# A change to a kernel

A Trainium2 kernel in raw Bass for eight cores. Each change is traced through the code before it is run; then its result is given, and at the end why.

## The inputs

From the reference program:

~~~python
kernel_name = 'mk_metaformer_d1_conv_nchw384_0df0a3'
~~~

The reference program's inputs, by name, type and shape, before any split over the cores:

~~~text
x: float32 [8, 384, 32, 32]
L0_conv_qkv_w: float32 [384, 1152]
L0_conv_qkv_b: float32 [1152]
L0_conv_proj_w: float32 [384, 384]
L0_conv_proj_b: float32 [384]
L0_conv_mlp_w1: float32 [2, 192]
L0_conv_mlp_b1: float32 [192]
L0_conv_mlp_w2: float32 [192, 8]
L0_conv_mlp_b2: float32 [8]
L0_ffn_W1: float32 [1536, 384]
L0_ffn_b1: float32 [1536]
L0_ffn_W2: float32 [384, 1536]
L0_ffn_b2: float32 [384]
~~~

## The kernel

This version passes the check below. Parts that the changes do not touch are left out, as marked.

~~~python
from contextlib import ExitStack
import concourse.bass as bass
from concourse import mybir
F32 = mybir.dt.float32
F16 = mybir.dt.float16
ALU = mybir.AluOpType
ACT = mybir.ActivationFunctionType
AX_X = mybir.AxisListType.X
P = 128
B, C, HT, WD = 8, 384, 32, 32
CORES = B
N = HT * WD
KC = C // P
HEADS = 8
D = C // HEADS
PAIRS = HEADS // 2
SEAT = P // 2
NT = N // P
RT = P // WD
HALF = N // 2
HT2 = NT // 2
MLP = max(32, C // 2)
MH = MLP // 2
FF = 4 * C
FK = FF // P
QB, QEPS = 128.0, 1e-5
CLIP = QB - QEPS
GROUPS = 5
FB = (B // GROUPS) * GROUPS
G1, G2 = FF // GROUPS, C // GROUPS
WS = 16.0
SCALE = D ** -0.5 / (WS * WS)
CS = 2048.0
PITCH = 2 * HT
PTS = 2 * HT * PITCH
ROW = (HT + NT * RT - RT - 1) * PITCH + WD
TCH = PTS // HALF
TDY = HALF // PITCH
RING = 3
QBUF = PAIRS
POOL_TILE = 4
KEEP = 6
AHEAD = 2
Z = 5
UNITS = 2 * PAIRS
QH, QL, KH, KL = range(4)
FOLD = C // 2
BLOCK = 4
FOLD_TO = FOLD // 16
LOT = 6
LOTS = [[(0, r + n, c) for n in range(LOT)] for r in range(0, FK, LOT) for c in range(KC)]
LOTS += [[(1, r, c + n) for n in range(LOT // KC) for r in range(KC)] for c in range(0, FK, LOT // KC)]
SIGNS = (FK, FF // HALF * KC)
LOTS1 = sum(lot[0][0] == 0 for lot in LOTS)
LAST = UNITS - 1
BESIDE = {
    (1, 1): [("sums", 0)],
    (1, 3): [("ot", 0)],
    (1, 5): [("rb", 0)],
    (1, 7): [("parts", 0)],
    (2, 0): [("qk", 0, 3)],
    (2, 1): [("sums", 1)],
    (2, 3): [("qk", 1, 3)],
    (2, 4): [("free",)],
    (2, 6): [("ot", 1), ("load", 0)],
    (2, 7): [("rb", 1)],
    (3, 0): [("parts", 1)],
    (3, 1): [("sums", 2)],
    (3, 4): [("ot", 2)],
    (3, 5): [("fold", 0, 0)],
    (3, 6): [("rb", 2), ("fold", 0, 1)],
    (3, 7): [("fold", 0, 2)],
    (4, 0): [("parts", 2)],
    (4, 1): [("sums", 3)],
    (4, 2): [("rsum", 0)],
    (4, 3): [("gsum", 0), ("sign", 0, 0), ("sign", 0, 1)],
    (4, 4): [("ot", 3), ("sign", 0, 2), ("sign", 0, 3)],
    (4, 5): [("rb", 3), ("sign", 0, 4), ("sign", 0, 5)],
    (4, 6): [("parts", 3), ("sign", 0, 6), ("sign", 0, 7)],
    (4, 7): [("sign", 0, 8), ("sign", 0, 9)],
    (5, 0): [("sign", 0, 10), ("sign", 0, 11), ("load", 1)],
    (5, 1): [("sums", 4), ("load", 2)],
    (5, 2): [("lot", 0)],
    (5, 3): [("lot", 1)],
    (5, 4): [("lot", 2)],
    (5, 5): [("lot", 3), ("fold", 1, 0)],
    (5, 6): [("lot", 4), ("fold", 1, 1)],
    (5, 7): [("ot", 4), ("lot", 5), ("fold", 1, 2)],
    (6, 0): [("lift",)],
    (6, 1): [("rb", 4), ("sums", 5)],
    (6, 2): [("rsum", 1), ("gsum", 1), ("sign", 1, 0), ("sign", 1, 1), ("sign", 1, 2)],
    (6, 3): [("parts", 4), ("ot", 5), ("sign", 1, 3)],
    (6, 4): [("sign", 1, 4), ("sign", 1, 5), ("sign", 1, 6)],
    (6, 5): [("rb", 5), ("sign", 1, 7)],
    (6, 6): [("sign", 1, 8)],
    (6, 7): [("parts", 5)],
    (7, 0): [("split",)],
    (7, 1): [("sums", 6), ("lot", 6)],
    (7, 2): [("ot", 6), ("lot", 7)],
    (7, 3): [("rb", 6), ("lot", 8)],
    (7, 4): [("parts", 6), ("lot", 9)],
    (7, 5): [("proj", 0, 0), ("lot", 10)],
    (7, 6): [("proj", 1, 0), ("lot", 11)],
    (7, 7): [("proj", 2, 0)],
}
def attention_steps():
    maxima = [("m", u, n) for u in range(UNITS) for n in range(NT)]
    out = [("qk", 0, 0), ("qk", 1, 0), ("v", 0), ("v", 1), ("qk", 0, 1), ("v", 2), ("m", 0, 0), ("m", 0, 1), ("qk", 1, 1),
           ("m", 0, 2), ("m", 0, 3), ("v", 3), ("m", 0, 4), ("m", 0, 5), ("qk", 0, 2), ("m", 0, 6), ("m", 0, 7),
           ("qk", 1, 2), ("ct", 0), ("m", 1, 0), ("m", 1, 1)]
    for u in range(UNITS):
        for j in range(NT):
            out += [("s", u, j)]
            last = u * NT + j - 2
            if last >= 0:
                out += [("pv", *divmod(last, NT))]
            n = (u + 1) * NT + j + AHEAD
            if n % 2 == 0:
                out += maxima[n:n + 2]
            if j == NT - AHEAD - 1 and u + 1 < UNITS:
                out += [("ct", u + 1)]
            out += BESIDE.get((u, j), [])
    return out
def tail_steps():
    out = [("pv", 7, 6), ("xs", 1, 0), ("pv", 7, 7), ("sums", 7), ("early", 0, 1), ("ot", 7), ("mean", 1, 0),
           ("sq", 1, 0), ("early", 1, 1), ("rb", 7), ("parts", 7), ("var", 1, 0), ("proj", 0, 1),
           ("proj", 1, 1), ("rstd", 1, 0), ("proj", 2, 1)]
    between = {0: [("xs", 1, 1)], 3: [("mean", 1, 1), ("sq", 1, 1)], 7: [("var", 1, 1)], 9: [("rstd", 1, 1)]}
    for o in range(FK):
        out += between.get(o, []) + [("f1", o, 0)]
    out += [("f1", o, 1) for o in range(FK)]
    return out
FIRST = [("mean", 0, 0), ("mean", 0, 1), ("var", 0, 0), ("var", 0, 1), ("rstd", 0, 0), ("rstd", 0, 1)]
LATE = [("gam", 0)] + [("f2", m, f) for f in range(2) for m in range(KC)] + [("gam", 1)]
STEPS = attention_steps() + tail_steps()
OUTS = [(m, f) for f in range(2) for m in range(KC)]
SHARED_OUTS = (2, 4)
OWN_OUTS = (0, 1, 3, 5)
FINISH = (("above", 0), ("above", 1), ("below", 0), ("both", 2), ("below", 1), ("above", 3), ("both", 4), ("below", 3),
          ("above", 5), ("below", 5))
BESIDE_BANK = ("ct", "rb", "gsum", "lot")
SIDE = RING + 1
WITHOUT_TILE = ("parts", "lift", "split", "pv", "sums", "sign", "load", "free", "fold", "rsum", "xs", "sq")
def ring_places():
    places, uses, count = {}, [0] * (RING + 2), [0, 0]
    for step in FIRST + STEPS + LATE:
        if step[0] in WITHOUT_TILE or step[0] == "ot" and step[1] < LAST or step in places:
            continue
        small = step in (("ot", LAST), ("rb", LAST)) or step[0] in ("mean", "var", "rstd") and step[1] == 1
        beside = step[0] in BESIDE_BANK and not small
        slot = RING + count[1] % 2 if small else SIDE if beside else count[0] % RING
        places[step] = (slot, uses[slot])
        if step[0] == "early":
            places[("proj", *step[1:])] = places[step]
        uses[slot] += 1
        if not beside:
            count[small] += 1
    return places
PLACE = ring_places()
def metaformer(nc, x, qkv_w, qkv_b, proj_w, proj_b, mlp_w1, mlp_b1, mlp_w2, mlp_b2, W1, b1, W2, b2, live_in, out):
    x_v = x.rearrange("(k p) h w -> p k (h w)", p=P)
    out_v = out.rearrange("(k p) h w -> p k (h w)", p=P)
    tab = nc.dram_tensor("tab", (HEADS, PTS), F32, kind="Internal").ap()
    es = ExitStack()
    def sbuf(name, shape, dt=F32):
        return es.enter_context(nc.sbuf_tensor(name, shape, dt))
    def sem(name):
        return es.enter_context(nc.semaphore(name))
    with es:
        program(nc, sbuf, sem, es, x_v, out_v, tab, qkv_w, qkv_b, proj_w, proj_b, mlp_w1, mlp_b1, mlp_w2, mlp_b2,
                W1, b1, W2, b2, live_in)
def program(nc, sbuf, sem, es, x_v, out_v, tab, qkv_w, qkv_b, proj_w, proj_b, mlp_w1, mlp_b1, mlp_w2, mlp_b2,
            W1, b1, W2, b2, live_in):
    ident, mean_w = (sbuf(n, [P, P]) for n in ("ident", "mean_w"))
    idh = sbuf("idh", [P, P], F16)
# ... lines 176 to 179 left out
    bias = sbuf("bias", [P, 2, 2, ROW])
    room = sbuf("room", [P, 7680])
    qk = sbuf("qk", [P, QBUF, 4, N], F16)
    v = sbuf("v", [P, NT, HEADS, SEAT])
    zp = sbuf("zp", [P, Z, 2, HALF])
    xo = sbuf("xo", [P, PAIRS, N])
    quot = sbuf("quot", [P, HALF])
    bv = quot[:, 0:C]
    std, rstd = (sbuf(n, [P, NT]) for n in ("std", "rstd"))
    cm = sbuf("cm", [P, 2, 2 * HT2])
    ct = sbuf("ct", [2 * HT2, 2, P], F16)
    rc, sums = (sbuf(n, [P, 2, HT2]) for n in ("rc", "sums"))
    qkb, qkb_in, qkb_cs = (sbuf(n, [P, 2 * PAIRS]) for n in ("qkb", "qkb_in", "qkb_cs"))
    pb = sbuf("pb", [P, KC])
# ... lines 194 to 203 left out
    def f16(flat, cols):
        return flat.bitcast(F16).rearrange("p (k n) -> p k n", n=cols)
    QKC = 2 * HEADS * SEAT
    WC = QKC + C
# ... lines 208 to 221 left out
    CH = 2 * HALF
    HID = 6
# ... lines 224 to 239 left out
    sq = [zp_flat[:, 0:KC * N].rearrange("p (k n) -> p k n", n=N),
          qk_flat[:, KC * N:2 * KC * N].rearrange("p (k n) -> p k n", n=N)]
    xs = [[zp_flat[:, KC * N + f * HALF:KC * N + (f + 1) * HALF] for f in range(2)],
          [room[:, PAIRS * C + FK * C // 2:raw_cols][:, 0:HALF]] * 2]
    fold = xn[:, :, :, :].rearrange("p s k n -> p (s k n)").bitcast(F32)[:, raw_cols // 2:raw_cols // 2 + BLOCK * FOLD]\
# ... lines 245 to 247 left out
    NV = NT * HEADS * SEAT // HALF
    h = [(v_flat[:, n * HALF:(n + 1) * HALF] if n < NV else qk_flat[:, (n - NV) * HALF:(n - NV + 1) * HALF])
         .bitcast(F16).rearrange("p (s n) -> p s n", s=2) for n in range(2 * FK)]
    ring = [es.enter_context(nc.psum_tensor(f"ring{i}", [P, 2 * HALF], F32)) for i in range(RING)]
    acc = es.enter_context(nc.psum_tensor("acc", [P, 2, HALF], F32))
    tiles = [*ring, *(acc[:, n, :] for n in range(2))]
    ready = [sem(f"ready{i}") for i in range(len(tiles))]
    free = [sem(f"free{i}") for i in range(len(tiles))]
# ... lines 256 to 265 left out
    S = {n: sem("s_" + n) for n in names}
# ... lines 267 to 270 left out
    max_in = [sem(f"max_in{i}") for i in range(2)]
    def taken(eng, tile):
        slot, c = PLACE[tile]
        eng.wait_ge(free[slot], c + 1)
        if slot == RING and c == 0:
            eng.wait_ge(S["osb_ready"], UNITS)
        if slot == SIDE and c == 0:
            eng.wait_ge(S["tab_ready"], 2)
        return tiles[slot], ready[slot]
    def filled(eng, tile):
        slot, c = PLACE[tile]
        eng.wait_ge(ready[slot], c + 1)
        return tiles[slot], free[slot]
    def read(eng, tile):
        slot, c = PLACE[tile]
        eng.wait_ge(free[slot], c + 2)
    def backwards(a):
        return bass.AP(a.tensor, a.offset + a.shape[1] - 1, [list(a.ap[0]), [-1, a.shape[1]]])
    def half(f):
        return slice(f * HALF, (f + 1) * HALF)
    def unit(u):
        return u // 2, u % 2
    def seat(hh):
        return slice(hh * SEAT, (hh + 1) * SEAT)
    def rows_of(a, at, heads, lines):
        dims = [list(d) for d in a.ap]
        return bass.AP(a.tensor, a.offset + at, [*dims[:heads], [PITCH, lines], [1, WD]])
    def image(a, heads=1):
        return a.rearrange("p (h y x) -> p h y x", h=heads, x=WD) if heads > 1 else \
            a.rearrange("p (y x) -> p y x", x=WD)
    def score_bias(u, j):
        p, f = unit(u)
        return rows_of(bias[:, p % 2, :, :], (RT * j + (HT // 2) * (1 - f)) * PITCH, 2, HT // 2)
    def max_bias(u, hh, i):
        p, f = unit(u)
        return rows_of(bias[:, p % 2, hh, :], (HT - RT - RT * (HT2 * f + i)) * PITCH, 1, HT)
    PARTS = [(k, a) for a in (0, QKC) for k in range(KC)]
    def weight_views(k, a):
        if a == 0:
            return (wtmp[:, k, 0:2 * C].rearrange("p (b d) -> p b d", d=D),
                    *(w[:, k, 0:QKC].rearrange("p (b d) -> p b d", d=SEAT)[:, :, 0:D] for w in (wh, wl)))
        return wtmp[:, k, 2 * C:], wh[:, k, a:], wl[:, k, a:]
    def remainder(eng, ops, ln, f, k, done):
        n = (2 * ln + f) * KC + k
        eng.wait_ge(S["xh_ready"], n + 1)
        ops.tensor_tensor(xn[:, 1, k, half(f)], xc[ln][:, k, half(f)], xn[:, 0, k, half(f)], ALU.subtract)\
            .then_inc(S[done], 1)
    FOLDS = FK // BLOCK * 5
    whole = [MH, 2, TDY, PITCH]
    def pre_chunk(eng, ops, c):
        eng.wait_ge(S["coord"], 7)
        ops.tensor_tensor(pre[c], at_y[:, :, c * TDY:(c + 1) * TDY].unsqueeze(3).to_broadcast(whole),
                          at_x.unsqueeze(2).to_broadcast(whole), ALU.add).then_inc(pre_ready[c % 2], 1)
    def probs(u, j):
        return zp[:, (u * NT + j) % Z, :, :]
    def lines(a):
        return a.rearrange("p h (y x) -> p h y x", x=WD)
    def probs_free(eng, u, j):
        n = u * NT + j
        if n >= Z:
            eng.wait_ge(S["pv_done"], n - Z + 1)
    block = es.enter_context(nc.Block())
    def load_bias(eng, p, parts):
        for r in parts:
            src = bass.AP(tab.tensor, tab.offset + 2 * p * PTS + r * PITCH, [[1, WD], [PTS, 2], [1, ROW]])
            eng.dma_start(bias[r * WD:(r + 1) * WD, p % 2, :, :], src).then_inc(bias_in[p], 16)
    @block.sync
    def _(sp):
        def load_weights(i):
            if i < 2:
                if i == 1:
                    sp.wait_ge(S["signs"], FK)
                sp.wait_ge(max_in[1], 32 * (2 + i))
                sp.dma_start(raw[i], (W1, W2)[i].rearrange("(k p) n -> p k n", p=P)).then_inc(raw_in[i], 16)
                return
            sp.wait_ge(S["wp_pads"], 1)
            for hh in range(2):
                sp.dma_start(wp[SEAT * hh:SEAT * hh + D, :, :],
                             proj_w.rearrange("(p t d) n -> t d p n", t=2, d=D)[hh]).then_inc(S["wp_in"], 16)
# ... lines 350 to 374 left out
            load_bias(sp, 1, range(RT))
        for kind, *at in STEPS:
            if kind == "ct" and at == [0]:
                with nc.allow_non_contiguous_dma(reason="biases by partition"):
                    sp.dma_start(pb[:, :], proj_b.rearrange("(k p) -> p k", p=P)).then_inc(S["late_in"], 16)
                    sp.dma_start(b1s[:, :], b1.rearrange("(k p) -> p k", p=P)).then_inc(S["late_in"], 16)
                    sp.dma_start(b2s[:, :], b2.rearrange("(k p) -> p k", p=P)).then_inc(S["late_in"], 16)
                    sp.dma_start(flag[:, :], live_in.to_broadcast([P, 1])).then_inc(S["flag_in"], 16)
            elif kind == "load":
                load_weights(*at)
            elif kind == "free":
                for step in (("qk", 1, 3), ("v", NT // 2 - 1)):
                    read(sp, step)
            elif kind == "s" and at[0] % 2 and at[1] == NT - 1 and at[0] // 2 + 2 < PAIRS:
                read(sp, ("s", *at))
                load_bias(sp, at[0] // 2 + 2, range(RT))
        for n, (m, f) in enumerate(OUTS):
            if n in SHARED_OUTS:
                sp.wait_ge(S["shared_out"], SHARED_OUTS.index(n) + 1)
            else:
                sp.wait_ge(S["out_ready"], OWN_OUTS.index(n) + 1)
            sp.dma_start(out_v[:, m, half(f)], t[:, m, half(f)]).then_inc(S["out_done"], 16)
        sp.wait_ge(S["out_done"], 16 * 2 * KC)
    @block.gpsimd
    def _(pool):
        nc.gpsimd.iota(steps_y[:, 0:PITCH], [[-1, PITCH]], base=HT - 1, channel_multiplier=0,
                       allow_small_or_imprecise_dtypes=True).then_inc(S["iotas"], 1)
        nc.gpsimd.memset(w2p, 0.0).then_inc(S["pads"], 1)
        nc.gpsimd.memset(b2c, 0.0).then_inc(S["pads"], 1)
        nc.gpsimd.memset(mean_w[:, :], 1.0 / C).then_inc(S["consts"], 1)
        nc.gpsimd.memset(eps[:, 0:1], 1e-6).then_inc(S["consts"], 1)
        nc.gpsimd.memset(eps[:, 1:2], 1e-5).then_inc(S["consts"], 1)
        nc.gpsimd.memset(qkb_in[:, :], 0.0).then_inc(S["qkb_pads"], 1)
        n = 0
        def shape(tile, base, pattern, step, fill=1.0, op=ALU.not_equal):
            nonlocal n
            if n:
                pool.wait_ge(S["masks"], n)
            nc.gpsimd.affine_select(out=tile, in_=tile, compare_op=op, fill=fill, base=base, pattern=pattern,
                                    channel_multiplier=step).then_inc(S["masks"], 1)
            n += 1
        def clear(tile, value=0.0):
            nonlocal n
            nc.gpsimd.memset(tile, value).then_inc(S["masks"], 1)
            n += 1
        clear(ident[:, :])
# ... lines 421 to 424 left out
        for hh in range(2):
# ... lines 426 to 436 left out
        nc.gpsimd.memset(v[:, :, :, D:], 1.0).then_inc(S["ones"], 1)
        for i, g in enumerate((G1, G2)):
            clear(mask[i][:, :, :], 1.0)
            for base, mult in ((0, 1), (g - 1, -1)):
                shape(mask[i][:, :, :], base, [[mult * P, rows[i]], [-mult * g, GROUPS]], mult, 0.0, ALU.is_ge)
        folds = 0
        def fold_rows(i, block):
# ... lines 444 to 447 left out
            while n >= FOLD_TO:
                if n == FOLD_TO and i and not block:
                    pool.wait_ge(S["gsums"], 1)
                if folds:
                    pool.wait_ge(S["folded"], folds)
                to = fold[:, :, 0:n] if n > FOLD_TO else part[:, at, :]
                nc.gpsimd.tensor_tensor(to, src[:, :, 0:n], src[:, :, n:2 * n], ALU.add).then_inc(S["folded"], 1)
                src, n, folds = fold, n // 2, folds + 1
        for kind, *at in STEPS:
            if kind == "load" and at[0] == 2:
                read(pool, ("s", 3, NT - 1))
                nc.gpsimd.memset(wp, 0.0).then_inc(S["wp_pads"], 1)
            elif kind == "split":
                pool.wait_ge(S["wp_high"], 1)
                nc.gpsimd.tensor_tensor(wpl, wp, wph, ALU.subtract).then_inc(S["wp_low"], 1)
            elif kind == "parts":
                u, = at
                p, f = unit(u)
                pool.wait_ge(S["xo_high"], u + 1)
                nc.gpsimd.tensor_tensor(xo_parts[:, p, f, 1, :], quot[:, :], xo_parts[:, p, f, 0, :], ALU.subtract)\
                    .then_inc(S["xo_low"], 1)
            elif kind == "s" and at[1] == POOL_TILE:
                u, j = at
                read(pool, ("s", u, j))
                pool.wait_ge(bias_in[u // 2], 16 * RT)
                scores = lines(probs(u, j))
                nc.gpsimd.tensor_tensor(scores, scores, score_bias(u, j), ALU.add).then_inc(S["pool_added"], 1)
            elif kind == "fold":
                fold_rows(*at)
            elif kind == "rstd" and at[0] == 1:
                remainder(pool, nc.gpsimd, 1, at[1], 0, "xl_pool")
        for i, n in enumerate(SHARED_OUTS):
            m, f = OUTS[n]
            pool.wait_ge(S["shared_clipped"], i + 1)
            nc.gpsimd.tensor_tensor(t[:, m, half(f)], t[:, m, half(f)], y2[:, m, half(f)], ALU.add)\
                .then_inc(S["shared_out"], 1)
    @block.tensor
    def _(pe):
        def table_chunk(c):
            pe.wait_ge(S["hid_ready"], c + 1)
            g = 32 * (c % RT)
            for a in range(2):
                last = nc.tensor.matmul(acc[g:g + 32, c // RT, :], w2p[:, a, :], hid[c][:, a, :], start=a == 0,
                                        stop=a == 1)
            last.then_inc(S["tab_made"], 1)
        def means(ln, f):
            buf, done = taken(pe, ("mean", ln, f))
            pe.wait_ge(S["xs_ready"], (2 * ln + f + 1) * (KC - 1))
            nc.tensor.matmul(buf[:, 0:HALF], mean_w[:, :], xs[ln][f], start=True, stop=True).then_inc(done, 1)
        def variances(ln, f):
            buf, done = taken(pe, ("var", ln, f))
            pe.wait_ge(S["sqs_ready"], (2 * ln + f + 1) * (KC - 1))
            for i in range(HT2):
                at = f * HALF + i * P
                last = nc.tensor.matmul(buf[:, i:i + 1], sq[ln][:, 0, at:at + P], mean_w[:, 0:1], start=True, stop=True)
            last.then_inc(done, 1)
        def spread_rstd(ln, f):
            buf, done = taken(pe, ("rstd", ln, f))
            pe.wait_ge(S["rstd_ready"], 2 * ln + f + 1)
            for i in range(HT2):
                c = f * HT2 + i
                last = nc.tensor.matmul(buf[:, i * P:(i + 1) * P], rstd[:, c:c + 1].to_broadcast([P, P]), ident[:, :],
                                        start=True, stop=True)
            last.then_inc(done, 1)
        terms = [(w, s, k) for w, s in ((wh, 0), (wl, 0), (wh, 1)) for k in range(KC)]
        def normalised(ln, f):
            pe.wait_ge(S["xl_pool"], 2 * ln + f + 1)
            pe.wait_ge(S["xl_dve"], (2 * ln + f + 1) * (KC - 1))
# ... lines 516 to 529 left out
        def project_v(n2):
            buf, done = taken(pe, ("v", n2))
            if n2 == 0:
                pe.wait_ge(S["wl_ready"], 2 * KC)
            for e in range(2):
                at = (2 * n2 + e) * P
                for n, (w, s, k) in enumerate(terms):
                    last = nc.tensor.matmul(buf[:, e * HALF:e * HALF + C], xn[:, s, k, at:at + P], w[:, k, QKC:WC],
                                            start=n == 0, stop=n == len(terms) - 1)
            last.then_inc(done, 1)
        def max_scores(u, n):
            if n % 2:
                return
            p, f = unit(u)
            if n == 0:
                for side in range(2):
                    read(pe, ("qk", side, p))
            both = [taken(pe, ("m", u, n + hh)) for hh in range(2)]
            at = N - (f * HT2 + n // 2 + 1) * P
            for e in range(2):
                for hh, (buf, done) in enumerate(both):
                    last = nc.tensor.matmul(buf[:, half(e)], qk[seat(hh), p, QH, at:at + P],
                                            qk[seat(hh), p, KH, half(e)], start=True, stop=True)
                    if e == 1:
                        last.then_inc(done, 1)
        def turn_maxima(u):
            buf, done = taken(pe, ("ct", u))
            read(pe, ("m", u, NT - 1))
            nc.tensor.transpose(buf[0:2 * HT2, 0:P], cm[:, u % 2, :], ident[:, :]).then_inc(done, 1)
        def scores(u, j):
            p, f = unit(u)
            buf, done = taken(pe, ("s", u, j))
            if j == 0:
                pe.wait_ge(max_in[u % 2], 32 * (u // 2 + 1))
            for n, (keys, queries) in enumerate(((KH, QH), (KH, QL), (KL, QH))):
                for hh in range(2):
                    last = nc.tensor.matmul(buf[:, half(hh)], qk[seat(hh), p, keys, j * P:(j + 1) * P],
                                            qk[seat(hh), p, queries, half(1 - f)], start=n == 0, stop=n == 2)
            last.then_inc(done, 1)
        def values(u, j):
            p, f = unit(u)
            pe.wait_ge(S["p_ready"], u * NT + j + 1)
            if j == 0:
                if u == 0:
                    pe.wait_ge(S["ones"], 1)
                    pe.wait_ge(S["tab_ready"], 2)
                    read(pe, ("v", NT // 2 - 1))
                if u >= 1:
                    pe.wait_ge(S["osb_ready"], u)
            for hh in range(2):
                last = nc.tensor.matmul(acc[SEAT * hh:SEAT * (hh + 1), 0, :], v[:, j, 2 * p + hh, :],
                                        zp[:, (u * NT + j) % Z, hh, :], start=j == 0, stop=j == NT - 1)
            last.then_inc(S["pv_done"], 1)
        def turn_sums(u):
            p, f = unit(u)
            buf, done = taken(pe, ("ot", u))
            pe.wait_ge(S["osb_ready"], u + 1)
            for i in range(HT2):
                last = nc.tensor.matmul(buf[:, 2 * i:2 * i + 2], xo[:, p, f * HALF + i:(f + 1) * HALF:HT2], pick[:, :],
                                        start=True, stop=True)
            last.then_inc(done, 1)
        def spread_sums(u):
            buf, done = taken(pe, ("rb", u))
            read(pe, ("ot", u)) if u == LAST else pe.wait_ge(S["rc_ready"], u + 1)
            for i in range(HT2):
                for hh in range(2):
                    last = nc.tensor.matmul(buf[SEAT * hh:SEAT * (hh + 1), i:HALF:HT2],
                                            rc[:, hh, i:i + 1].to_broadcast([P, SEAT]), ident[:, :],
                                            start=True, stop=True)
            last.then_inc(done, 1)
        def group_sums(i):
            buf, done = taken(pe, ("gsum", i))
            pe.wait_ge(S["gsums"], i + 1)
            nc.tensor.matmul(buf[:, 0:GROUPS], mean_w[:, :], gs[i][:, :], start=True, stop=True).then_inc(done, 1)
        def turn_lot(q):
            buf, done = taken(pe, ("lot", q))
            i = LOTS[q][0][0]
            if q in (0, LOTS1):
                pe.wait_ge(S["idh_ready"], 1)
                pe.wait_ge(S["signs"], sum(SIGNS[:i + 1]))
            dst = buf[:, :].bitcast(F16)
            for n, (_, r, c) in enumerate(LOTS[q]):
                last = nc.tensor.transpose(dst[:, n * P:(n + 1) * P], sg[i][:, r, c * P:(c + 1) * P], idh[:, :])
            last.then_inc(done, 1)
        def project_out(m, f, early=False):
            step = ("early", m, f) if early else ("proj", m, f)
            first = early or ("early", m, f) not in PLACE
            buf, done = taken(pe, step) if first else (tiles[PLACE[step][0]], ready[PLACE[step][0]])
            if (m, f) == (0, 0):
                pe.wait_ge(S["wp_low"], 1)
            for p in range(0 if first else PAIRS - 1, PAIRS - 1 if early else PAIRS):
                for n, (w, part) in enumerate(((wph, 0), (wpl, 0), (wph, 1))):
                    if m == 0 and p in (0, PAIRS - 1) and n != 1:
                        pe.wait_ge(S[("xo_high", "xo_low")[part]], UNITS - 1 + f if p else UNITS - 3 + f)
                    last = nc.tensor.matmul(buf[:, 0:HALF], w[:, p, m * P:(m + 1) * P], xo_parts[:, p, f, part, :],
                                            start=p == n == 0, stop=p == PAIRS - 1 and n == 2)
            if not early:
                last.then_inc(done, 1)
        def project_early(m, f):
            project_out(m, f, early=True)
# ... lines 630 to 642 left out
        def spread_max(s):
            buf, done = taken(pe, ("gam", s))
            pe.wait_ge(S[f"am{s}"], 1)
            nc.tensor.matmul(buf[:, 0:P], am1[:, s:s + 1].to_broadcast([P, P]), ident[:, :], start=True, stop=True)\
                .then_inc(done, 1)
# ... lines 648 to 658 left out
        def keep_clock(n):
            for _ in range(n):
                nc.tensor.matmul(acc[:, 0, 0:P], mean_w[:, :], mean_w[:, :], start=True, stop=True)
# ... lines 662 to 672 left out
        does = {"qk": project_qk, "v": project_v, "m": max_scores, "ct": turn_maxima, "s": scores, "pv": values,
                "ot": turn_sums, "rb": spread_sums, "gsum": group_sums, "lot": turn_lot, "proj": project_out,
                "early": project_early, "f1": first_layer, "mean": means, "var": variances, "rstd": spread_rstd}
# ... lines 676 to 686 left out
    def _(act):
        def squares(ln, f):
            for k in range(KC):
                if k < KC - 1:
                    act.wait_ge(S["xc_ready"], (2 * ln + f) * (KC - 1) + k + 1)
                else:
                    read(act, ("mean", ln, f))
                nc.scalar.activation(sq[ln][:, k, half(f)], xc[ln][:, k, half(f)], ACT.Square)\
                    .then_inc(S["sq_ready"], 1)
        def deviation(ln, f):
            buf, done = filled(act, ("var", ln, f))
            nc.scalar.activation(std[:, f * HT2:(f + 1) * HT2], buf[:, 0:HT2], ACT.Sqrt, bias=eps[:, ln:ln + 1])\
                .then_inc(done, 1)
        def high_parts(ln, f):
            for k in range(KC):
                if k < KC - 1:
                    act.wait_ge(S["xn_ready"], (2 * ln + f) * (KC - 1) + k + 1)
                else:
                    read(act, ("rstd", ln, f))
                nc.scalar.activation(xn[:, 0, k, half(f)], xc[ln][:, k, half(f)], ACT.Copy).then_inc(S["xh_ready"], 1)
        def qk_high(s, p):
            buf, _ = filled(act, ("qk", s, p))
            c = s * PAIRS + p
            if (s, p) == (0, 0):
                act.wait_ge(S["qkb_ready"], 2)
            nc.scalar.activation(qk[:, p, KH if s else QH, :], buf[:, :] if s else backwards(buf[:, :]),
                                 ACT.Identity, bias=qkb[:, c:c + 1]).then_inc(S["qh_ready"], 1)
        def maxima_out(u):
            buf, done = filled(act, ("ct", u))
            if u >= 2:
                act.wait_ge(max_in[u % 2], 32 * (u // 2))
            nc.scalar.activation(ct[:, u % 2, :], buf[0:2 * HT2, 0:P], ACT.Copy, scale=-1.0 / CS).then_inc(done, 1)
            p, f = unit(u)
            read(act, ("ct", u))
            for hh in range(2):
                act.dma_start(qk[SEAT * hh + D:SEAT * hh + D + 1, p, QH, half(1 - f)],
                              ct[hh * HT2:(hh + 1) * HT2, u % 2, :]).then_inc(max_in[u % 2], 16)
        def exponentials(u, j):
            if j == POOL_TILE:
                buf, done = filled(act, ("s", u, j))
                probs_free(act, u, j)
                nc.scalar.activation(probs(u, j), buf[:, :].rearrange("p (h n) -> p h n", h=2), ACT.Copy)\
                    .then_inc(done, 1)
                return
            for tile in (POOL_TILE, j) if j == POOL_TILE + 1 else (j,):
                if tile == POOL_TILE:
                    act.wait_ge(S["pool_added"], u + 1)
                else:
                    read(act, ("s", u, tile))
                nc.scalar.activation(probs(u, tile), probs(u, tile), ACT.Exp, scale=SCALE).then_inc(S["p_ready"], 1)
        def products_out(u):
            p, f = unit(u)
            act.wait_ge(S["pv_done"], (u + 1) * NT)
            nc.scalar.activation(backwards(xo[:, p, half(f)]), acc[:, 0, :], ACT.Copy).then_inc(S["osb_ready"], 1)
            if u < LAST:
                act.wait_ge(S["osb_ready"], u + 1)
                if u > 0:
                    act.wait_ge(S["rc_ready"], u)
                for hh in range(2):
                    row = xo[SEAT * hh + D:SEAT * hh + D + 1, p, half(f)]
                    act.dma_start(sums[:, hh, :], row.rearrange("o (t i) -> o t i", i=HT2)).then_inc(S["sums_in"], 16)
        def quotients_high(u):
            p, f = unit(u)
            read(act, ("rb", u))
            nc.scalar.activation(xo_parts[:, p, f, 0, :], quot[:, :], ACT.Copy).then_inc(S["xo_high"], 1)
        def lift_image():
            act.wait_ge(S["late_in"], 48)
            for m in range(KC):
                nc.scalar.activation(t[:, m, :], t[:, m, :], ACT.Identity, bias=pb[:, m:m + 1])\
                    .then_inc(S["t_ready"], 1)
        def split_weights():
            act.wait_ge(S["wp_lifted"], 1)
            act.wait_ge(S["signs"], sum(SIGNS))
            nc.scalar.activation(wph, wp, ACT.Copy).then_inc(S["wp_high"], 1)
        def take_signs(i, n):
            act.wait_ge(S["chain"], 5 * (i + 1))
            if i == 1 and n == 0:
                filled(act, ("lot", LOTS1 - 1))
            r, part = divmod(n, SIGNS[i] // rows[i])
            at = slice(None) if i == 0 else half(part)
            nc.scalar.activation(sg[i][:, r, at], raw[i][:, r, at], ACT.Sign, bias=rm[i][:, r:r + 1],
                                 scale=live[i][:, r:r + 1]).then_inc(S["signs"], 1)
        def lot_out(q):
            buf, done = filled(act, ("lot", q))
            i, r, c = LOTS[q][0]
            dst = w1t[:, c, r * P:(r + LOT) * P] if i == 0 else \
                w2t[:, c:c + LOT // KC, :].rearrange("p c n -> p (c n)")
            nc.scalar.activation(dst, buf[:, :].bitcast(F16)[:, 0:LOT * P], ACT.Copy).then_inc(done, 1)
        def first_out(o, f):
            buf, done = filled(act, ("f1", o, f))
            nc.scalar.activation(y[:, o, f, :], buf[:, 0:HALF], ACT.Identity, bias=b1s[:, o:o + 1])\
                .then_inc(done, 1)
        def second_out(m, f):
            buf, done = filled(act, ("f2", m, f))
            nc.scalar.activation(y2[:, m, half(f)], buf[:, 0:HALF], ACT.Identity, bias=b2s[:, m:m + 1])\
                .then_inc(done, 1)
        for s in free:
            act.sem_inc(s, 1)
        def high_weights(parts):
            for k, a in parts:
                src, high, _ = weight_views(k, a)
                nc.scalar.activation(high, src, ACT.Copy, scale=WS).then_inc(S["wh_ready"], 1)
        for c in range(TCH):
            act.wait_ge(pre_ready[c % 2], c // 2 + 1)
            nc.scalar.activation(hid[c], pre[c].rearrange("p a y x -> p a (y x)"), ACT.Gelu).then_inc(S["hid_ready"], 1)
        for f in range(2):
            squares(0, f)
        act.wait_ge(S["tab_out"], 16 * RT)
        load_bias(act, 0, range(RT // 2, RT))
        act.wait_ge(S["wqkv_in"], 16)
        high_weights(PARTS[0:KC])
        for f in range(2):
            deviation(0, f)
        for f in range(2):
            high_parts(0, f)
        high_weights(PARTS[KC:])
        act.wait_ge(S["masks"], 2)
        nc.scalar.activation(idh[:, :], ident[:, :], ACT.Copy).then_inc(S["idh_ready"], 1)
        does = {"qk": qk_high, "ct": maxima_out, "s": exponentials, "sums": products_out,
                "sign": take_signs, "lot": lot_out, "f1": first_out, "mean": squares, "var": deviation,
                "rstd": high_parts, "parts": quotients_high, "lift": lift_image, "split": split_weights}
        for kind, *at in STEPS:
            if kind == "f1" and at == [0, 0]:
                act.wait_ge(S["late_in"], 48)
            if kind in does:
                does[kind](*at)
        act.wait_ge(S["s_ready0"], 1)
        for f in range(2):
            for k in range(FK):
                nc.scalar.activation(y[:, k, f, :], y[:, k, f, :], ACT.Gelu, scale=sc[:, 0:1])\
                    .then_inc(S["g_ready"], 1)
        for f in range(2):
            for m in range(KC):
                second_out(m, f)
        act.wait_ge(S["s_ready1"], 1)
        for n in SHARED_OUTS:
            m, f = OUTS[n]
            nc.scalar.activation(y2[:, m, half(f)], y2[:, m, half(f)], ACT.Copy, scale=sc[:, 1:2]).then_inc(S["scaled"], 1)
    @block.vector
    def _(dve):
        def channel_sum(ln, f):
            for k in range(KC):
                dve.wait_ge(x_in[k], 16) if ln == 0 else read(dve, ("proj", k, f))
                if k > 0:
                    n = (2 * ln + f) * (KC - 1) + k
                    if k > 1:
                        dve.wait_ge(S["xs_ready"], n - 1)
                    nc.vector.tensor_tensor(xs[ln][f], t[:, 0, half(f)] if k == 1 else xs[ln][f], t[:, k, half(f)],
                                            ALU.add).then_inc(S["xs_ready"], 1)
        def centred(ln, f):
            buf, done = filled(dve, ("mean", ln, f))
            for k in range(KC):
                nc.vector.tensor_tensor(xc[ln][:, k, half(f)], t[:, k, half(f)], buf[:, 0:HALF], ALU.subtract)\
                    .then_inc(S["xc_ready"] if k < KC - 1 else done, 1)
        def square_sum(ln, f):
            for k in range(1, KC):
                n = (2 * ln + f) * (KC - 1) + k
                dve.wait_ge(S["sq_ready"], (2 * ln + f) * KC + k + 1)
                if k > 1:
                    dve.wait_ge(S["sqs_ready"], n - 1)
                nc.vector.tensor_tensor(sq[ln][:, 0, half(f)], sq[ln][:, 0, half(f)], sq[ln][:, k, half(f)], ALU.add)\
                    .then_inc(S["sqs_ready"], 1)
        def inverse(ln, f):
            read(dve, ("var", ln, f))
            at = slice(f * HT2, (f + 1) * HT2)
            nc.vector.reciprocal(rstd[:, at], std[:, at]).then_inc(S["rstd_ready"], 1)
        def normalise(ln, f):
            buf, done = filled(dve, ("rstd", ln, f))
            for k in range(KC):
                nc.vector.tensor_tensor(xc[ln][:, k, half(f)], xc[ln][:, k, half(f)], buf[:, 0:HALF], ALU.mult)\
                    .then_inc(S["xn_ready"] if k < KC - 1 else done, 1)
            for k in range(1, KC):
                remainder(dve, nc.vector, ln, f, k, "xl_dve")
        def qk_rest(s, p):
            buf, done = filled(dve, ("qk", s, p))
            c = s * PAIRS + p
            dve.wait_ge(S["qh_ready"], 2 * p + s + 1)
            nc.vector.scalar_tensor_tensor(out=qk[:, p, KL if s else QL, :],
                                           in0=buf[:, :] if s else backwards(buf[:, :]), scalar=qkb[:, c:c + 1],
                                           in1=qk[:, p, KH if s else QH, :], op0=ALU.add, op1=ALU.subtract)\
                .then_inc(done, 1)
        def v_out(n2):
            buf, done = filled(dve, ("v", n2))
            if n2 == 0:
                dve.wait_ge(S["bv_in"], 16)
            for e in range(2):
                last = nc.vector.scalar_tensor_tensor(out=v[:, 2 * n2 + e, :, 0:D],
                                                      in0=buf[:, e * HALF:e * HALF + C].rearrange("p (h d) -> p h d", d=D),
                                                      scalar=1.0 / WS, in1=bv.rearrange("p (h d) -> p h d", d=D),
                                                      op0=ALU.mult, op1=ALU.add)
            last.then_inc(done, 1)
        def row_max(u, n):
            p, f = unit(u)
            i, hh = divmod(n, 2)
            if f == 0 and n == 0:
                dve.wait_ge(bias_in[p], 16 * RT)
            buf, done = filled(dve, ("m", u, n))
            to = hh * HT2 + HT2 - 1 - i
            nc.vector.tensor_tensor_reduce(out=image(buf[:, :]), in0=image(buf[:, :]), in1=max_bias(u, hh, i), scale=1.0,
                                           scalar=-3.0e38, op0=ALU.add, op1=ALU.max,
                                           accum_out=cm[:, u % 2, to:to + 1]).then_inc(done, 1)
        def add_bias(u, j):
            buf, done = filled(dve, ("s", u, j))
            probs_free(dve, u, j)
            nc.vector.tensor_tensor(lines(probs(u, j)), image(buf[:, :], 2), score_bias(u, j), ALU.add)\
                .then_inc(done, 1)
        def divide(u):
            p, f = unit(u)
            buf, done = filled(dve, ("rb", u))
            if u:
                dve.wait_ge(S["xo_low"], u)
            nc.vector.tensor_tensor(quot[:, :], xo[:, p, half(f)], buf[:, 0:HALF], ALU.mult).then_inc(done, 1)
        def inverse_sums(u):
            if u < LAST:
                dve.wait_ge(S["sums_in"], 32 * (u + 1))
                nc.vector.reciprocal(rc[:, :, :], sums[:, :, :]).then_inc(S["rc_ready"], 1)
                return
            buf, done = filled(dve, ("ot", u))
            nc.vector.reciprocal(rc[:, :, :], buf[:, 0:2 * HT2].rearrange("p (i h) -> p h i", h=2)).then_inc(done, 1)
        n_chain = 0
        def link(ins):
            nonlocal n_chain
            n_chain += 1
            ins.then_inc(S["chain"], 1)
            dve.wait_ge(S["chain"], n_chain)
# ... lines 912 to 922 left out
        def group_means(i):
            g, shape = (G1, G2)[i], [P, rows[i], GROUPS]
            buf, done = filled(dve, ("gsum", i))
            nc.vector.tensor_scalar(gm[i][:, :], buf[:, 0:GROUPS], -float(C) / (g * cols[i]), None, ALU.mult)\
                .then_inc(done, 1)
            read(dve, ("gsum", i))
            link(nc.vector.tensor_tensor(prod[i][:, :, :], mask[i][:, :, :],
                                         gm[i][:, :].unsqueeze(1).to_broadcast(shape), ALU.mult))
            link(nc.vector.tensor_reduce(out=rm[i][:, :], in_=prod[i][:, :, :], axis=AX_X, op=ALU.add))
        def residual(m, f):
            buf, done = filled(dve, ("proj", m, f))
            if (m, f) == (0, 0):
                dve.wait_ge(S["t_ready"], KC)
            nc.vector.scalar_tensor_tensor(out=t[:, m, half(f)], in0=buf[:, 0:HALF], scalar=1.0 / WS,
                                           in1=t[:, m, half(f)], op0=ALU.mult, op1=ALU.add).then_inc(done, 1)
        def largest(src, s, n):
            nc.vector.tensor_reduce(out=am[:, s, n:n + 1], in_=src, axis=AX_X, op=ALU.max, apply_absolute_value=True)\
                .then_inc(S[f"max{s}"], 1)
        def scale_of(s, n):
            dve.wait_ge(S[f"max{s}"], n)
            nc.vector.tensor_reduce(out=am1[:, s:s + 1], in_=am[:, s, 0:n], axis=AX_X, op=ALU.max)\
                .then_inc(S[f"am{s}"], 1)
            buf, done = filled(dve, ("gam", s))
            nc.vector.tensor_reduce(out=gam[:, s:s + 1], in_=buf[:, 0:P], axis=AX_X, op=ALU.max).then_inc(done, 1)
            read(dve, ("gam", s))
            nc.vector.tensor_scalar(ge[:, s:s + 1], gam[:, s:s + 1], QEPS, 1.0 / QB, ALU.add, ALU.mult)\
                .then_inc(S[f"link{s}"], 1)
            dve.wait_ge(S[f"link{s}"], 1)
            nc.vector.reciprocal(sc[:, s:s + 1], ge[:, s:s + 1]).then_inc(S[f"s_ready{s}"], 1)
        def first_max(o, f):
            read(dve, ("f1", o, f))
            largest(y[:, o, f, :], 0, f * FK + o)
        def hidden(k, f):
            n = f * FK + k
            dve.wait_ge(S["g_ready"], n + 1)
            nc.vector.tensor_scalar(h[n][:, 0, :], y[:, k, f, :], CLIP, None, ALU.min).then_inc(S["hh_ready"], 1)
            dve.wait_ge(S["hh_ready"], n + 1)
            nc.vector.scalar_tensor_tensor(out=h[n][:, 1, :], in0=y[:, k, f, :], scalar=CLIP,
                                           in1=h[n][:, 0, :], op0=ALU.min, op1=ALU.subtract)\
                .then_inc(S["hl_ready"], 1)
# ... lines 963 to 970 left out
        for a in range(2):
            nc.vector.tensor_scalar(at_y[:, a, :], steps_y[:, PITCH:], w1c[:, 0, a:a + 1], b1c[:, a:a + 1],
                                    ALU.mult, ALU.add).then_inc(S["coord"], 1)
            nc.vector.tensor_scalar(at_x[:, a, :], steps_y[:, PITCH:], w1c[:, 1, a:a + 1], None, ALU.mult)\
                .then_inc(S["coord"], 1)
        def lift(columns, parts):
            dve.wait_ge(S["wh_ready"], parts)
            nc.vector.tensor_scalar(wtmp[:, :, columns], wtmp[:, :, columns], WS, None, ALU.mult).then_inc(S["lifted"], 1)
        def table_out(r):
            dve.wait_ge(S["tab_made"], RT * (r + 1))
            nc.vector.tensor_scalar(tab_s[:, r, :], acc[:, r, :], b2c, 1.0 / SCALE, ALU.add, ALU.mult)\
                .then_inc(S["tab_ready"], 1)
        for c in (0, 2, 4, 6):
# ... lines 984 to 991 left out
        for f in range(2):
            square_sum(0, f)
        lift(slice(0, 2 * C), KC)
        dve.wait_ge(S["qkb_in_s"], 32)
        dve.wait_ge(S["masks"], 7)
        nc.vector.tensor_scalar(qkb_in[:, :], qkb_in[:, :], WS, None, ALU.mult).then_inc(S["qkb_ready"], 1)
        for f in range(2):
            inverse(0, f)
        dve.wait_ge(S["qkb_ready"], 1)
        nc.vector.tensor_tensor(qkb[:, :], qkb_in[:, :], qkb_cs[:, :], ALU.add).then_inc(S["qkb_ready"], 1)
        for f in range(2):
            normalise(0, f)
        lift(slice(2 * C, 3 * C), 2 * KC)
        def lift_weights():
            dve.wait_ge(S["wp_in"], 32)
            nc.vector.tensor_scalar(wp, wp, WS, None, ALU.mult).then_inc(S["wp_lifted"], 1)
        does = {"split": lift_weights, "qk": qk_rest, "v": v_out, "m": row_max, "s": add_bias, "ot": inverse_sums,
                "rb": divide, "gsum": group_means, "proj": residual, "mean": centred, "var": inverse, "rstd": normalise,
                "xs": channel_sum, "sq": square_sum, "rsum": row_sums,
                "f1": first_max}
        for kind, *at in STEPS:
            if kind in does and (kind != "s" or at[1] != POOL_TILE):
                does[kind](*at)
        scale_of(0, 2 * FK)
        dve.wait_ge(S["flag_in"], 16)
        nc.vector.tensor_scalar(hi[:, :], flag[:, :], CLIP, None, ALU.mult).then_inc(S["bound"], 1)
        nc.vector.tensor_scalar(lo[:, :], flag[:, :], -CLIP, None, ALU.mult).then_inc(S["bound"], 1)
        for f in range(2):
            for k in range(FK):
                hidden(k, f)
        for f in range(2):
            for m in range(KC):
                read(dve, ("f2", m, f))
                largest(y2[:, m, half(f)], 1, f * KC + m)
        scale_of(1, 2 * KC)
        dve.wait_ge(S["s_ready1"], 1)
        dve.wait_ge(S["bound"], 2)
        for step, n in FINISH:
            m, f = OUTS[n]
            tile = y2[:, m, half(f)]
            if step == "above":
                nc.vector.tensor_scalar(tile, tile, sc[:, 1:2], hi[:, 0:1], ALU.mult, ALU.min).then_inc(S["clipped"], 1)
            elif step == "below":
                dve.wait_ge(S["clipped"], OWN_OUTS.index(n) + 1)
                nc.vector.scalar_tensor_tensor(out=t[:, m, half(f)], in0=tile, scalar=lo[:, 0:1], in1=t[:, m, half(f)],
                                               op0=ALU.max, op1=ALU.add).then_inc(S["out_ready"], 1)
            else:
                dve.wait_ge(S["scaled"], SHARED_OUTS.index(n) + 1)
                nc.vector.tensor_scalar(tile, tile, hi[:, 0:1], lo[:, 0:1], ALU.min, ALU.max)\
                    .then_inc(S["shared_clipped"], 1)
_SHAPES = {"x": (C, HT, WD), "L0_conv_qkv_w": (C, 3 * C), "L0_conv_qkv_b": (3 * C,), "L0_conv_proj_w": (C, C),
# ... lines 1043 to 1045 left out
def build(nc):
    args = [nc.dram_tensor(name, shape, F32, kind="ExternalInput").ap() for name, shape in _SHAPES.items()]
    metaformer(nc, *args, nc.dram_tensor("out", (C, HT, WD), F32, kind="ExternalOutput").ap())
    return nc
def kernel(**inputs):
    import numpy as np
    from concourse.bacc import Bacc
    from concourse.bass_utils import run_bass_kernel_spmd
    shared = {name: np.ascontiguousarray(inputs[name]) for name in _SHAPES if name not in ("x", "live")}
    x = np.asarray(inputs["x"])
    each = [{"x": np.ascontiguousarray(x[b]), "live": np.full((1, 1), float(b < FB), np.float32), **shared}
            for b in range(CORES)]
    nc = build(Bacc("TRN2", target_bir_lowering=False, num_devices=1))
    r = run_bass_kernel_spmd(nc, each, core_ids=list(range(CORES)))
    return np.stack([r.results[b]["out"] for b in range(CORES)])
~~~

## The check

Each version is built for the chip and then run in the instruction-level simulator with its race detector on. The run must end, and the outputs must be finite and agree with the reference within bounds. A version can fail by a data race, a semaphore race, a deadlock, NaN or inf, wrong values, a read of memory that it has not written, or a refusal by the build. The simulator fills memory that was never written with NaN and refuses most reads of bytes that still belong to an earlier tile.

## Change 1, to the kernel above

~~~diff
--- before.py
+++ after.py
@@ -38,7 +38,8 @@
 TDY = HALF // PITCH
 RING = 3
 QBUF = PAIRS
-POOL_TILE = 4
+POOL_TILES = [(1, 4, 6)] * 3 + [(1, 3), (1, 4, 6), (1, 3), (1, 4, 6), (1, 4)]
+POOL_LAG = 2
 KEEP = 6
 AHEAD = 2
 Z = 5
@@ -103,6 +104,9 @@
     (7, 6): [("proj", 1, 0), ("lot", 11)],
     (7, 7): [("proj", 2, 0)],
 }
+def by_pool(n):
+    u, j = divmod(n, NT)
+    return j in POOL_TILES[u]
 def attention_steps():
     maxima = [("m", u, n) for u in range(UNITS) for n in range(NT)]
     out = [("qk", 0, 0), ("qk", 1, 0), ("v", 0), ("v", 1), ("qk", 0, 1), ("v", 2), ("m", 0, 0), ("m", 0, 1), ("qk", 1, 1),
@@ -110,10 +114,12 @@
            ("qk", 1, 2), ("ct", 0), ("m", 1, 0), ("m", 1, 1)]
     for u in range(UNITS):
         for j in range(NT):
+            t = u * NT + j
             out += [("s", u, j)]
-            last = u * NT + j - 2
-            if last >= 0:
-                out += [("pv", *divmod(last, NT))]
+            out += [("e", *divmod(n, NT)) for n in (t - POOL_LAG,) if n >= 0 and by_pool(n)]
+            out += [("e", u, j)] * (not by_pool(t))
+            out += [("pv", *divmod(n, NT)) for n in (t - 2,) if n >= 0 and not by_pool(n)]
+            out += [("pv", *divmod(n, NT)) for n in (t - POOL_LAG - 1,) if n >= 0 and by_pool(n)]
             n = (u + 1) * NT + j + AHEAD
             if n % 2 == 0:
                 out += maxima[n:n + 2]
@@ -140,7 +146,7 @@
           ("above", 5), ("below", 5))
 BESIDE_BANK = ("ct", "rb", "gsum", "lot")
 SIDE = RING + 1
-WITHOUT_TILE = ("parts", "lift", "split", "pv", "sums", "sign", "load", "free", "fold", "rsum", "xs", "sq")
+WITHOUT_TILE = ("e", "parts", "lift", "split", "pv", "sums", "sign", "load", "free", "fold", "rsum", "xs", "sq")
 def ring_places():
     places, uses, count = {}, [0] * (RING + 2), [0, 0]
     for step in FIRST + STEPS + LATE:
@@ -157,6 +163,8 @@
             count[small] += 1
     return places
 PLACE = ring_places()
+POOLED = [(u, j) for u in range(UNITS) for j in POOL_TILES[u]]
+E_AT, PV_AT = ({tuple(at): n for n, at in enumerate(at for kind, *at in STEPS if kind == what)} for what in ("e", "pv"))
 def metaformer(nc, x, qkv_w, qkv_b, proj_w, proj_b, mlp_w1, mlp_b1, mlp_w2, mlp_b2, W1, b1, W2, b2, live_in, out):
     x_v = x.rearrange("(k p) h w -> p k (h w)", p=P)
     out_v = out.rearrange("(k p) h w -> p k (h w)", p=P)
@@ -328,7 +336,7 @@
     def probs_free(eng, u, j):
         n = u * NT + j
         if n >= Z:
-            eng.wait_ge(S["pv_done"], n - Z + 1)
+            eng.wait_ge(S["pv_done"], PV_AT[divmod(n - Z, NT)] + 1)
     block = es.enter_context(nc.Block())
     def load_bias(eng, p, parts):
         for r in parts:
@@ -466,7 +474,7 @@
                 pool.wait_ge(S["xo_high"], u + 1)
                 nc.gpsimd.tensor_tensor(xo_parts[:, p, f, 1, :], quot[:, :], xo_parts[:, p, f, 0, :], ALU.subtract)\
                     .then_inc(S["xo_low"], 1)
-            elif kind == "s" and at[1] == POOL_TILE:
+            elif kind == "s" and at[1] in POOL_TILES[at[0]]:
                 u, j = at
                 read(pool, ("s", u, j))
                 pool.wait_ge(bias_in[u // 2], 16 * RT)
@@ -568,7 +576,7 @@
             last.then_inc(done, 1)
         def values(u, j):
             p, f = unit(u)
-            pe.wait_ge(S["p_ready"], u * NT + j + 1)
+            pe.wait_ge(S["p_ready"], E_AT[u, j] + 1)
             if j == 0:
                 if u == 0:
                     pe.wait_ge(S["ones"], 1)
@@ -578,7 +586,7 @@
                     pe.wait_ge(S["osb_ready"], u)
             for hh in range(2):
                 last = nc.tensor.matmul(acc[SEAT * hh:SEAT * (hh + 1), 0, :], v[:, j, 2 * p + hh, :],
-                                        zp[:, (u * NT + j) % Z, hh, :], start=j == 0, stop=j == NT - 1)
+                                        zp[:, (u * NT + j) % Z, hh, :], start=PV_AT[u, j] == u * NT, stop=PV_AT[u, j] == u * NT + NT - 1)
             last.then_inc(S["pv_done"], 1)
         def turn_sums(u):
             p, f = unit(u)
@@ -721,19 +729,16 @@
             for hh in range(2):
                 act.dma_start(qk[SEAT * hh + D:SEAT * hh + D + 1, p, QH, half(1 - f)],
                               ct[hh * HT2:(hh + 1) * HT2, u % 2, :]).then_inc(max_in[u % 2], 16)
+        def scores_out(u, j):
+            buf, done = filled(act, ("s", u, j))
+            probs_free(act, u, j)
+            nc.scalar.activation(probs(u, j), buf[:, :].rearrange("p (h n) -> p h n", h=2), ACT.Copy).then_inc(done, 1)
         def exponentials(u, j):
-            if j == POOL_TILE:
-                buf, done = filled(act, ("s", u, j))
-                probs_free(act, u, j)
-                nc.scalar.activation(probs(u, j), buf[:, :].rearrange("p (h n) -> p h n", h=2), ACT.Copy)\
-                    .then_inc(done, 1)
-                return
-            for tile in (POOL_TILE, j) if j == POOL_TILE + 1 else (j,):
-                if tile == POOL_TILE:
-                    act.wait_ge(S["pool_added"], u + 1)
-                else:
-                    read(act, ("s", u, tile))
-                nc.scalar.activation(probs(u, tile), probs(u, tile), ACT.Exp, scale=SCALE).then_inc(S["p_ready"], 1)
+            if j in POOL_TILES[u]:
+                act.wait_ge(S["pool_added"], POOLED.index((u, j)) + 1)
+            else:
+                read(act, ("s", u, j))
+            nc.scalar.activation(probs(u, j), probs(u, j), ACT.Exp, scale=SCALE).then_inc(S["p_ready"], 1)
         def products_out(u):
             p, f = unit(u)
             act.wait_ge(S["pv_done"], (u + 1) * NT)
@@ -802,13 +807,13 @@
         high_weights(PARTS[KC:])
         act.wait_ge(S["masks"], 2)
         nc.scalar.activation(idh[:, :], ident[:, :], ACT.Copy).then_inc(S["idh_ready"], 1)
-        does = {"qk": qk_high, "ct": maxima_out, "s": exponentials, "sums": products_out,
+        does = {"qk": qk_high, "ct": maxima_out, "s": scores_out, "e": exponentials, "sums": products_out,
                 "sign": take_signs, "lot": lot_out, "f1": first_out, "mean": squares, "var": deviation,
                 "rstd": high_parts, "parts": quotients_high, "lift": lift_image, "split": split_weights}
         for kind, *at in STEPS:
             if kind == "f1" and at == [0, 0]:
                 act.wait_ge(S["late_in"], 48)
-            if kind in does:
+            if kind in does and (kind != "s" or at[1] in POOL_TILES[at[0]]):
                 does[kind](*at)
         act.wait_ge(S["s_ready0"], 1)
         for f in range(2):
@@ -1010,7 +1015,7 @@
                 "xs": channel_sum, "sq": square_sum, "rsum": row_sums,
                 "f1": first_max}
         for kind, *at in STEPS:
-            if kind in does and (kind != "s" or at[1] != POOL_TILE):
+            if kind in does and (kind != "s" or at[1] not in POOL_TILES[at[0]]):
                 does[kind](*at)
         scale_of(0, 2 * FK)
         dve.wait_ge(S["flag_in"], 16)
~~~

### Trace

1. The diff, in order.
   - `POOL_TILE` becomes `POOL_TILES` per unit: units 0, 1, 2, 4, 6 take (1,4,6), units 3 and 5 take (1,3), unit 7 takes (1,4). `POOL_LAG = 2` and `by_pool` are new.
   - `attention_steps` gains "e" steps, and the pooled "pv" moves to three tiles after its "s".
   - "e" joins `WITHOUT_TILE`, so ring slots are unaffected.
   - `POOLED`, `E_AT` and `PV_AT` are new tables.
   - `probs_free` waits on `pv_done` through `PV_AT`; this guards the five `zp` slots.
   - The Pool add runs on more tiles and reads `bias` and `zp`.
   - `values` waits on `p_ready` through `E_AT`; its start/stop flags come from `PV_AT` (PSUM `acc[:,0,:]`).
   - ACT splits into `scores_out` and `exponentials`; DVE skips the pooled tiles.

2. Are all "e" and "pv" steps emitted exactly once? At t=0 only e(0,0) appears. At t=1, tile (0,1) is pooled, so no e is emitted. At t=3 the list gets e(0,1), e(0,3), pv(0,1-behind) where n=t-2=1 is pooled and so skipped. At t=4 it gets pv(0,2), then pv(0,1). At the end, unit 7 pools only 1 and 4: e(7,4) comes at j=6, pv(7,5) and then pv(7,4) at j=7, and the fixed tail supplies pv(7,6) and pv(7,7). That gives 64 of each, so every lookup exists.

3. Does the PV accumulation stay within a unit? Tile 0 is never pooled, so pv(u,0) comes at (u,2) and is first, with `PV_AT` = 8u. Where 6 is pooled, both tiles 7 and 6 fall at (u+1,1): the list has pv(u,7), then pv(u,6). Both precede "sums" u in `BESIDE` at (u+1,1). So start sits on `PV_AT` 8u and stop on 8u+7, and `products_out` waiting for `pv_done` ≥ 8(u+1) covers all eight. The next unit's start at (u+1,2) waits for `osb_ready`. The accumulation holds.

4. Semaphore values. `p_ready` is incremented only by ACT, in "e" order, and PE waits for `E_AT+1`. Example: unit 0 order is e0, e2, e1, e3, e5, e4, e7, then e6 at t=8; pv(0,1) waits for 3. `pool_added` is incremented by Pool in "s" order; `POOLED.index` follows (u,j), the same order. `pv_done` is incremented by PE alone, whose matmuls complete in program order as the Trainium skill states. Each increment has one producer, so no wait is ambiguous.

5. Can a `zp` slot be overwritten early? Tile n reuses the slot of n-5; pv(n-5) is issued at t=n-3, or n-2 if pooled, before s(n). Tile (1,7) is n=15 and waits for pv of n=10, (1,2). Both new writers, `add_bias` and `scores_out`, call `probs_free`. The Pool add waits for the ACT copy through `read(pool, ("s", u, j))`, and the exponential waits for `pool_added`. The slot chain closes.

6. Could the lag deadlock? ACT at t waits on the Pool add of t-2, whose Pool position is s(t-2), earlier in `STEPS`. Pool's own waits there are on an ACT copy at s(t-2) and on `bias_in`. The slot wait points to a pv at t-2 or earlier. Every printed edge among these points backwards in `STEPS`, so no cycle forms. The body of `fold_rows` is partly left out.

7. The new ACT copy and Pool add use the same views as before, with PSUM read by ACT and only SBUF touched by Pool, as the Trainium skill requires for GpSimd. Nothing illegal appears.

8. Who else touches what the Pool add reads? It reads `score_bias(u, j)`, from `bias[:, p % 2]`. SP rewrites that buffer: `elif kind == "s" and at[0] % 2 and at[1] == NT - 1 and at[0] // 2 + 2 < PAIRS: read(sp, ("s", *at)); load_bias(sp, at[0] // 2 + 2, range(RT))`. It fires for u=1 (pair 2 into buffer 0) and u=3 (pair 3 into buffer 1). The only wait is `free` of s(u,7), which DVE's `add_bias(u,7)` increments. Does that imply the Pool adds are done?

9. Before the change, the sole pooled tile was 4. PE ran pv(u,4) at t=6, before s(u,7), and that pv waited for the exponential, which waited for `pool_added`. So SP's wait covered Pool through PE order.

10. After it, u=1 pools 1, 4 and 6. Tile 6: e(1,6) is at (2,0) and pv(1,6) at (2,1), both after s(1,7). The list near there is s(1,6), e(1,4), e(1,6 absent), pv(1,3 absent or earlier by its rule), m(3,0), m(3,1), s(1,7). Correction to that listing: tile 3 of unit 1 is not pooled, so its pv comes at j=5; at j=6 n=t-2=4 is pooled and n=t-3=3 is not, hence no pv at all there.

11. Is there another route? The ring sequence s(1,6), m(3,0), m(3,1), s(1,7) uses three slots, so s(1,7) returns to the slot of s(1,6). `taken` therefore needs the ACT copy of (1,6), not the Pool add that follows it. DVE's `add_bias(1,7)` waits for `ready` and for pv(1,2); `row_max(3,0)` and `row_max(3,1)` wait on PE tiles. `divide(0)` takes no `xo_low` wait. SP itself waits on nothing else between. Even pv(1,4) is now at j=7, after s(1,7), so the add of (1,4) has lost its cover too.

12. Do the bytes overlap? For u=1, p=0 and f=1, `score_bias(1,6)` starts at (4·6+0)·64 = 1536 and covers 16 lines of 32, up to element 2528, in both heads of `bias[:,0]`. `load_bias(sp, 2, range(RT))` writes all 3808 elements of both heads in `bias[:,0]` on all 128 partitions. The DMA write and the Pool read share bytes with no ordering.

13. Unit 3 pools (1,3): pv(3,3) comes at j=6, before s(3,7), so PE order still covers buffer 1. Unit 2 shares buffer 1 but finished earlier. The fault is limited to the load at s(1,7).

14. Weighing: counts, accumulation and slots hold, and no cycle appears. The missing order between Pool's reads for (1,6), and for (1,4), and SP's reload of `bias[:,0]` is present on every schedule as a dependency gap, so the race detector should report it before any output is compared. Wrong values would need the DMA actually to land first. The forecast is a data race on `bias`.

Verdict before the run: it fails with a data race (chance of passing: 5 in 100).

### Result

The version failed with a data race.

~~~text
RaceCondition: Single-core race (core 0)
WRITE(bias) without proper synchronization with prior op READ(bias) which is Pool instruction #43, but this WRITE is only synchronized with Pool instructions through #42. The current op is SDMA packets on HWDGE queue of SP (qSPDynamicHW) engines 0,1,2,3,4,5,6,7,8,9,10,11,12,13,14,15 (#29 on engine 0).
Prior Instruction I-196 :  PL TensorTensor wait:S[bias_in0]>=64 out=[dt.float32@zp_set+2048:[[5120, 128], [1, 1024]]] in=[dt.float32@zp_set+2048:[[5120, 128], [1, 1024]], dt.float32@bias_set+1024:[[15232, 128], [3808, 2], [64, 16], [1, 32]]] op=AluOpType.add  update:S[s_pool_added]++1
Current Instruction I-86 :  SP DMACopy wait:S[free0]>=21 out=[dt.float32@bias_set:[[15232, 32], [3808, 2], [1, 3808]]] in=[dt.float32@tab_set+16384:[[1, 32], [4096, 2], [1, 3808]]] queue=qSPDynamicHW mode=Copy oob_is_err=True cce_op=AluOpType.bypass single_packet=False ant_dge_precooked=True  update:S[bias_in2]+=16
~~~

## Trying a fix

Step 11 found this. The prior read's bias_set+1024 and zp_set+2048 identify tile (1,4), Pool #43; SP's write of bias_set waits only for free0>=21, covering Pool through #42. SP needs the unit's last `pool_added` count, 6 here and 11 for unit 3's reload.

~~~diff
--- before.py
+++ after.py
@@ -396,4 +396,5 @@
             elif kind == "s" and at[0] % 2 and at[1] == NT - 1 and at[0] // 2 + 2 < PAIRS:
                 read(sp, ("s", *at))
+                sp.wait_ge(S["pool_added"], POOLED.index((at[0], POOL_TILES[at[0]][-1])) + 1)
                 load_bias(sp, at[0] // 2 + 2, range(RT))
         for n, (m, f) in enumerate(OUTS):
~~~

Count 6 includes the adds of (1,4) and (1,6), so no Pool read of pair 0's bias remains when SP issues the reload. Pool increments in `POOLED` order, and the awaited adds precede s(1,7) in `STEPS`, so no backward cycle appears. The `PV_AT` accumulation and `zp` slot waits recount correctly. Left-out aliases of `room`, `xn` and `qk` leave a small risk of a second, hidden race. Chance of passing: 88 in 100.

The patched version passed the check.

The run confirms that the added wait clears the race in the simulator; the patched version was not run on a chip. It cures the fault and keeps every pooled tile and the lag. It gives up the overlap of pair 2's reload with unit 1's last Pool adds. The cause's "11 for unit 3's reload" is not a need: pv(3,3) runs on PE before s(3,7), so that wait repeats an order already there.

## Why change 1 failed

The deciding rule, from the Trainium skill and the code: different engines, and an engine and another engine's DMA, are ordered only by semaphores, and one reader's completion covers a reader on another engine only where a chain of waits joins them. `read(sp, ("s", *at))` shows that DVE's add of (1,7) and what is ordered before it are done; after the change the Pool adds of (1,4) and (1,6) are not among that. The old order put pv(1,4), which follows the Pool add and its Exp, on PE before s(1,7). A chip could therefore add pair 2's bias to pair 0's scores; not run.

The trace in hindsight. The forecast was right. Steps 8 to 11 decided it: they found SP's single wait, the lost cover through PE order, and no other route. Step 10 leads with (1,6), whose gap is real too, though (1,4) is the one reported. Recounts agree on the e order in unit 0, pv(1,4) at j=7, pv(1,6) at (2,1), elements 1536 to 2528, and 3808 elements per head. Step 5 calls `add_bias` a new writer, but the diff does not touch it. Step 6 left `fold_rows` open; the patched version, which leaves the lag in place, ends its run, which settles that doubt for the simulator.

To carry over. When a change delays the consumer of an engine's result, list every buffer that engine reads and check whether a refill relied on that consumer's old place in a queue; here SP's `bias` reload relied on PE running pv(1,4) before s(1,7).
